# Re-spacing of the vector engine's work between the search links, with the attention finish split into single links, and a matching reorder of the scalar engine's step

A Trainium2 kernel in raw Bass, reviewed for correctness before it was run.

## The reference

~~~python
import numpy as np
import jax
import jax.numpy as jnp
def _softmax(x, axis=-1):
    return jax.nn.softmax(x, axis=axis)
def _gelu(x):
    return jax.nn.gelu(x, approximate=True)
def _silu(x):
    return jax.nn.silu(x)
def _sigmoid(x):
    return jax.nn.sigmoid(x)
def _layernorm(x, axis=-1, eps=1e-5):
    m = jnp.mean(x, axis=axis, keepdims=True)
    v = jnp.var(x, axis=axis, keepdims=True)
    return (x - m) / jnp.sqrt(v + eps)
def _scatter_add(tgt, idx, src, axis=0):
    return tgt.at[idx].add(src)
def _segment_sum(src, seg, n):
    return jax.ops.segment_sum(src, seg, n)
kernel_name = 'mk_adj_resnorm_d2_adj_256_4e2169'
def setup_inputs(seed: int = 0):
    np.random.seed(seed)
    _w = jnp.asarray
    def _rec_inputs():
        import jax
        import jax.numpy as jnp
        _gk = jax.random.key(seed)
        x = -0.0005146 + 1 * jax.random.normal(jax.random.fold_in(_gk, 1), (8, 2048, 256), jnp.float32)
        _a = jax.random.bernoulli(jax.random.fold_in(_gk, 2), 0.0078125, (8, 2048, 2048))
        _a = jnp.logical_or(_a, jnp.swapaxes(_a, -1, -2))
        _a = jnp.logical_or(_a, jnp.eye(2048, dtype=bool))
        adj = _a.astype(jnp.int32)
        return x, adj
    x, adj = _rec_inputs()
    def _L0_gnn_setup():
        import jax, jax.numpy as jnp
        import numpy as np
        B, N, C, OUT, S = (4, 2048, 256, 256, 25)
        DENSITY = 0.008
        key = jax.random.key(seed)
        kA, kX, kW = jax.random.split(key, 3)
        A = jax.random.bernoulli(kA, DENSITY, (B, N, N)).astype(jnp.int32)
        X = jax.random.normal(kX, (B, N, C), dtype=jnp.float32)
        W = jax.random.normal(kW, (2 * C, OUT), dtype=jnp.float32) * np.float32(1.0 / np.sqrt(2 * C))
        b = jnp.zeros((OUT,), dtype=jnp.float32)
        return {'A': A, 'X': X, 'W': W, 'b': b}
    _L0_gnn_all = _L0_gnn_setup()
    _L0_gnn_in = {k: v for k, v in _L0_gnn_all.items() if k in ('W', 'b', )}
    del _L0_gnn_all
    def _L1_gnn_setup():
        import jax, jax.numpy as jnp
        import numpy as np
        B, N, D = (8, 1024, 256)
        H, HO = (4, 64)
        T = 5
        NEG = -1000000000.0
        EPS = 1e-06
        key = jax.random.key(seed)
        ks = jax.random.split(key, 6)
        nodes_embed = jax.random.normal(ks[0], (B, N, D), dtype=jnp.float32)
        node_adj = jax.random.randint(ks[1], (B, N, N), 0, T + 1)
        W = jax.random.normal(ks[2], (H, D, HO), dtype=jnp.float32) * (1.0 / np.sqrt(D))
        a_src = jax.random.normal(ks[3], (H, T, HO), dtype=jnp.float32) * 0.1
        a_dst = jax.random.normal(ks[4], (H, T, HO), dtype=jnp.float32) * 0.1
        bias = jnp.zeros((H, HO), dtype=jnp.float32)
        ln_gamma = jnp.ones((H, HO), dtype=jnp.float32)
        ln_beta = jnp.zeros((H, HO), dtype=jnp.float32)
        return {'nodes_embed': nodes_embed, 'node_adj': node_adj, 'W': W, 'a_src': a_src, 'a_dst': a_dst, 'bias': bias, 'ln_gamma': ln_gamma, 'ln_beta': ln_beta}
    _L1_gnn_all = _L1_gnn_setup()
    _L1_gnn_in = {k: v for k, v in _L1_gnn_all.items() if k in ('W', 'a_src', 'a_dst', 'bias', 'ln_gamma', 'ln_beta', )}
    del _L1_gnn_all
    return {
        "x": x,
        "adj": adj,
        "L0_gnn_W": _L0_gnn_in["W"],
        "L0_gnn_b": _L0_gnn_in["b"],
        "L1_gnn_W": _L1_gnn_in["W"],
        "L1_gnn_a_src": _L1_gnn_in["a_src"],
        "L1_gnn_a_dst": _L1_gnn_in["a_dst"],
        "L1_gnn_bias": _L1_gnn_in["bias"],
        "L1_gnn_ln_gamma": _L1_gnn_in["ln_gamma"],
        "L1_gnn_ln_beta": _L1_gnn_in["ln_beta"],
    }
def reference(x, adj, L0_gnn_W, L0_gnn_b, L1_gnn_W, L1_gnn_a_src, L1_gnn_a_dst, L1_gnn_bias, L1_gnn_ln_gamma, L1_gnn_ln_beta):
    import jax
    import jax.numpy as jnp
    def _L0_gnn_ref(A, X, W, b):
        import jax, jax.numpy as jnp
        import numpy as np
        B, N, C, OUT, S = (4, 2048, 256, 256, 25)
        DENSITY = 0.008
        mask = A != 0
        neg_inf = jnp.float32(-jnp.inf)
        pri = -jnp.arange(N, dtype=jnp.float32)
        scores = jnp.where(mask, pri, neg_inf)
        vals, idx = jax.lax.top_k(scores, S)
        valid = vals > neg_inf
        feats = jax.vmap(lambda x, i: x[i])(X, idx)
        feats = jnp.where(valid[..., None], feats, neg_inf)
        agg = feats.max(axis=2)
        degree = mask.sum(axis=-1)
        agg = jnp.where((degree <= S)[..., None], jnp.maximum(agg, 0.0), agg)
        h = jnp.concatenate([X, agg], axis=-1)
        out = jax.nn.relu(jnp.einsum('bnf,fo->bno', h, W) + b)
        return out
    def _L1_gnn_ref(nodes_embed, node_adj, W, a_src, a_dst, bias, ln_gamma, ln_beta):
        import jax, jax.numpy as jnp
        import numpy as np
        B, N, D = (8, 1024, 256)
        H, HO = (4, 64)
        T = 5
        NEG = -1000000000.0
        EPS = 1e-06
        h = jnp.einsum('bnd,hde->bhne', nodes_embed, W)
        e_src = jnp.einsum('bhne,hte->bhtn', h, a_src)
        e_dst = jnp.einsum('bhne,hte->bhtn', h, a_dst)
        n_types = a_src.shape[1]
        weight = jnp.zeros(h.shape[:2] + (h.shape[2], h.shape[2]), dtype=h.dtype)
        for t in range(n_types):
            mask = (node_adj == t + 1).astype(h.dtype)[:, None]
            weight = weight + mask * (e_src[:, :, t, :, None] + e_dst[:, :, t, None, :])
        weight = jax.nn.leaky_relu(weight, negative_slope=0.01)
        weight = jnp.where(node_adj[:, None] == 0, NEG, weight)
        attention = jax.nn.softmax(weight, axis=-1)
        dst = jnp.einsum('bhij,bhje->bhie', attention, h) + bias[None, :, None, :]
        out = jax.nn.relu(dst) + h
        mu = out.mean(axis=-1, keepdims=True)
        var = out.var(axis=-1, keepdims=True)
        out = (out - mu) / jnp.sqrt(var + EPS) * ln_gamma[None, :, None, :] + ln_beta[None, :, None, :]
        b, hh, n, e = out.shape
        return out.transpose(0, 2, 1, 3).reshape(b, n, hh * e)
    x = _layernorm(x + _L0_gnn_ref(adj, x, L0_gnn_W, L0_gnn_b), axis=-1)
    x = _layernorm(x + _L1_gnn_ref(x, adj, L1_gnn_W, L1_gnn_a_src, L1_gnn_a_dst, L1_gnn_bias, L1_gnn_ln_gamma, L1_gnn_ln_beta), axis=-1)
    return x
_drawn_inputs = setup_inputs
def setup_inputs(seed=0):
    import zlib
    import numpy as np
    out = dict(_drawn_inputs(seed))
    spreads = {'L0_gnn_b': (0.0, 0.1),
     'L1_gnn_bias': (0.0, 0.1),
     'L1_gnn_ln_gamma': (1.0, 0.2),
     'L1_gnn_ln_beta': (0.0, 0.1)}
    factors = {'L1_gnn_a_src': 3.118}
    for name, (base, spread) in spreads.items():
        noise = np.random.default_rng([zlib.crc32(name.encode()), seed]).standard_normal(out[name].shape)
        drawn = base * np.exp(spread * noise) if base else spread * noise
        out[name] = jnp.asarray(drawn.astype(out[name].dtype))
    for name, factor in factors.items():
        out[name] = (out[name] * factor).astype(out[name].dtype)
    return out
~~~

## The kernel before

This version passed the check below.

Parts that the change does not touch are left out, as marked.

~~~python
from contextlib import ExitStack
import concourse.bass as bass
from concourse import mybir
ALU = mybir.AluOpType
ACT = mybir.ActivationFunctionType
AX = mybir.AxisListType
F32 = mybir.dt.float32
F16 = mybir.dt.float16
BF16 = mybir.dt.bfloat16
I32 = mybir.dt.int32
U32 = mybir.dt.uint32
U8 = mybir.dt.uint8
P = 128
B, N, C = 8, 2048, 256
HEADS, HO = 4, 64
HW = HO + 1
S = 25
JT = N // P
TILES = B * JT
QT = 4
IB = QT * P
QUADS = TILES // QT
BQ = JT // QT
RING = 6
WORD = 16
WORDS = N // WORD
WPT = P // WORD
NIB = 4
TOP = 32
CH = 5
CR = S // CH
FIRST = S + 1
HALF = JT // 2
UNITS = JT * 2
US = UNITS // QT
UVB = 4
BIG = 3.0e38
FIN = QT * (BQ + 1)
LN0_EPS = 1e-5
HEAD_EPS = 1e-6
LEAK = 0.01
class Quad:
    def __init__(self, eng, q, first, last):
        self.eng, self.q, self.first, self.last, self.par = eng, q, first, last, first // BQ % 2
    def on(self, u, lag):
        here = [0 <= QT * q + u - lag < TILES for q in (self.first, self.last)]
        assert here[0] == here[1]
# ... lines 48 to 80 left out
def after(quad, u, ahead):
    return quad.q + (u + ahead) // QT, (u + ahead) % QT
class Chain:
    def __init__(self, eng, sem, between=None):
        self.eng, self.sem, self.n, self.between = eng, sem, 0, between
    def then(self, instruction):
# ... lines 87 to 90 left out
        self.eng.wait_ge(self.sem, self.n)
    def end(self):
        self.eng.sem_clear(self.sem)
def layers_program(nc, x, adj, w0, b0, w1, a_src, a_dst, bias1, gamma, beta,
                   c_id16, c_id32, c_pack, c_wordkey, c_nib, c_mask, c_col, c_base, out):
# ... lines 96 to 98 left out
    xh_dram = nc.dram_tensor("xh_dram", (B * N, 2 * C), F32).ap()
    r_dram = nc.dram_tensor("r_dram", (HEADS, B * N), F32).ap()
# ... lines 101 to 103 left out
    with ctx:
        def sb(name, shape, dt):
            return ctx.enter_context(nc.sbuf_tensor(name, shape, dt))
        def ps(name, shape, dt):
            return ctx.enter_context(nc.psum_tensor(name, shape, dt))
        def sem(name):
            return ctx.enter_context(nc.semaphore(name))
# ... lines 111 to 120 left out
        wcat = sb("wcat", [P, 2, C + 2 * HEADS], F32)
        bias_b = sb("bias_b", [P, C], F32)
        gamma_b = sb("gamma_b", [P, C], F32)
        beta_b = sb("beta_b", [P, C], F32)
        eps0 = sb("eps0", [P, 1], F32)
        eps1 = sb("eps1", [P, 1], F32)
# ... lines 127 to 134 left out
        topi = sb("topi", [P, FIRST], I32)
        part = sb("part", [P, FIRST, NIB], I32)
        high = sb("high", [P, FIRST], I32)
        value = sb("value", [P, FIRST, NIB], F32)
# ... lines 139 to 160 left out
        rden = sb("rden", [P, QT, HEADS], F32)
        dst = sb("dst", [P, QT, C], F32)
        xr = sb("xr", [P, QT, C], F32)
        sth = sb("sth", [P, QT * HEADS, 6], F32)
        mvh = sb("mvh", [P, QT * HEADS, 2], F32)
        sdh = sb("sdh", [P, QT * HEADS], F32)
        rsh = sb("rsh", [P, QT * HEADS], F32)
        stf = sb("stf", [P, QT, 6], F32)
        mvf = sb("mvf", [P, QT, 2], F32)
# ... lines 170 to 224 left out
        s_x1load = sem("s_x1load")
        s_fin = sem("s_fin")
        s_mvh = sem("s_mvh")
        s_sdh = sem("s_sdh")
# ... lines 229 to 232 left out
        consts = [(id16[:], c_id16), (id32[:], c_id32), (pack[:], c_pack), (wordkey[:], c_wordkey),
                  (nibkey[:], c_nib), (bitmask[:], c_mask), (colkey[:], c_col),
                  (w0_sb[:], w0.rearrange("(c p) o -> p c o", p=P)),
                  (b0_sb[:], b0.rearrange("(a n) -> a n", a=1)),
                  (bias_b[:], bias1.rearrange("h e -> (h e)").partition_broadcast(P)),
                  (gamma_b[:], gamma.rearrange("h e -> (h e)").partition_broadcast(P)),
                  (beta_b[:], beta.rearrange("h e -> (h e)").partition_broadcast(P)),
                  (rowbase[:], c_base),
                  (dst[:, 0, :].rearrange("p (h e) -> p h e", h=HEADS), a_src[:, 0, :].partition_broadcast(P)),
                  (dst[:, 1, :].rearrange("p (h e) -> p h e", h=HEADS), a_dst[:, 0, :].partition_broadcast(P)),
                  (wcat[:, 0, 0:C].rearrange("p (h e) -> p h e", h=HEADS), w1.rearrange("h (c p) e -> p c h e", p=P)[:, 0]),
                  (wcat[:, 1, 0:C].rearrange("p (h e) -> p h e", h=HEADS), w1.rearrange("h (c p) e -> p c h e", p=P)[:, 1])]
        CONST = 16 * len(consts)
        block = ctx.enter_context(nc.Block())
        @block.sync
        def _(sp):
# ... lines 249 to 253 left out
            def step(quad, u):
                s, p = QT * quad.q + u, u % 2
                if quad.on(u, -2):
                    for v in quad.reach(lambda q: QT * q + u + 2):
                        sp.wait_ge(s_mask, v)
                        sp.sem_inc(s_go["sp"], 1)
                    sp.dma_start(adj_sb[:], adj_rows[bass.ds((s + 2) * P, P), :]).then_inc(s_adj, 16)
                if quad.on(u, 0):
                    for v in quad.reach(lambda q: QT * q + u - 1):
                        sp.wait_ge(s_r0, v)
                        sp.sem_inc(s_go["sp"], 1)
                    sp.dma_start(xt[p][:], x_rows[bass.ds(s * P, P), :]).then_inc(s_x[p], 16)
                if quad.on(u, 2):
                    for v in quad.reach(lambda q: QT * q + u - 1):
                        sp.wait_ge(s_proj, v)
                        sp.sem_inc(s_go["sp"], 1)
                    sp.dma_start(xh_dram[bass.ds((s - 2) * P, P), :], xh[p][:].rearrange("p a c -> p (a c)")).then_inc(s_xhst[p], 16)
                    sp.dma_start(r_dram[:, bass.ds((s - 2) * P, P)], er[p][:]).then_inc(s_rst[p], 16)
                if u == 1 and quad.on(u, QT * BQ - QT):
                    m = quad.q - BQ + 1
                    for o in range(2):
# ... lines 275 to 282 left out
                    sp.dma_start(dst_rb, src_rb).then_inc(s_rb, 16)
                fin = quad.on(u, FIN)
                if u == 0 and quad.on(u, FIN + QT):
                    for v in quad.reach(lambda q: q - BQ - 1):
                        sp.wait_ge(s_out, v)
                        sp.sem_inc(s_go["sp"], 1)
                    sp.dma_start(out_blocks[:, bass.ds((quad.q - BQ - 2) * QT, QT), :], xr[:]).then_inc(s_st, 16)
                if fin and u == 0:
                    for v in quad.reach(lambda q: 16 * (q - BQ - 1)):
                        sp.wait_ge(s_st, v)
                        sp.sem_inc(s_go["sp"], 1)
                    for o in range(2):
                        for v in quad.reach(lambda q: 32 * (q - BQ)):
                            sp.wait_ge(s_xhst[o], v)
                            sp.sem_inc(s_go["sp"], 1)
                    sp.dma_start(xr[:], xh_blocks[:, bass.ds((quad.q - BQ - 1) * QT, QT), C:2 * C]).then_inc(s_hload, 16)
                if fin and u == 2:
                    for v in quad.reach(lambda q: q - BQ):
                        sp.wait_ge(s_hused, v)
                        sp.sem_inc(s_go["sp"], 1)
                    sp.dma_start(xr[:], xh_blocks[:, bass.ds((quad.q - BQ - 1) * QT, QT), 0:C]).then_inc(s_x1load, 16)
            run_quads(sp, step)
            sp.wait_ge(s_st, 16 * QUADS)
# ... lines 306 to 309 left out
        def _(pool):
            def step(quad, u):
                if not quad.on(u, 0):
                    return
                p = u % 2
# ... lines 315 to 327 left out
        def _(act):
            act.wait_ge(s_const, CONST)
            act.wait_ge(s_setup, 1)
            def mask(quad, u, g_of):
                for v in quad.reach(lambda q: 16 * (QT * q + u + g_of + 1)):
                    act.wait_ge(s_adj, v)
                for v in quad.reach(lambda q: 2 * (QT * q + u + g_of)):
                    act.wait_ge(s_T, v)
                nc.scalar.activation(mask_sb[:], adj_sb[:], ACT.Sign).then_inc(s_mask, 1)
            def transposed(quad, u, g_of):
                qg, ug = after(quad, u, g_of)
                for hf in range(2):
                    for v in quad.reach(lambda q: 2 * (QT * q + u + g_of) + hf + 1):
                        act.wait_ge(s_T, v)
                    for v in quad.reach(lambda q: QT * q + u + g_of):
                        act.wait_ge(s_key, v)
                    src = pT[hf][:, :].rearrange("p (j i) -> p j i", i=P)
                    nc.scalar.activation(stage[:, hf * HALF:(hf + 1) * HALF, :], src, ACT.Square).then_inc(s_stage, 1)
                    for v in quad.reach(lambda q: q + (u + g_of) // QT + 1):
                        act.wait_ge(s_blk, v)
                    nc.scalar.activation(maskT[:, bass.ds(qg % RING * JT + hf * HALF, HALF), ug * P:(ug + 1) * P],
                                         src, ACT.Square).then_inc(s_ring, 1)
            def scaled(quad, u, n, ahead=0):
                ua = (u + ahead) % QT
                jt, hh, k = QT * ua + n // 2, n % 2, n % UVB
                qa = quad.q + (u + ahead) // QT
                if u + ahead < QT:
                    q_j = lambda h: qj[:, (1 - quad.par) * JT + jt, h:h + 1]
                else:
                    slot = (qa - BQ) // BQ % 2 * JT + jt
                    q_j = lambda h: qj[:, bass.ds(slot, 1), h:h + 1].rearrange("p a h -> p (a h)")
                for v in quad.reach(lambda q: UNITS * (q - BQ) + US * (u + ahead) + n - UVB + 1):
                    act.wait_ge(s_pe, v)
                    act.sem_inc(s_go["act"], 1)
                for i in range(2):
                    h = 2 * hh + i
                    last = nc.scalar.activation(uv[k][:, i, :], rb[:, bass.ds(qa % 2, 1), h, :].rearrange("p a i -> p (a i)"),
                                                ACT.Copy, scale=q_j(h))
                last.then_inc(s_v, 1)
            def scaled_units(quad, u, a, b):
                if quad.on(u, QT * BQ):
                    for n in range(a, b):
                        scaled(quad, u, n)
            def step(quad, u):
                next_attends = quad.on(u, QT * BQ - 1)
                if quad.on(u, QT * BQ) or next_attends:
                    act.wait_ge(s_proj, projected(quad, u))
                if quad.on(u, 1):
                    for v in quad.reach(lambda q: QT * q + u):
                        act.wait_ge(s_xaT, v)
                    for v in quad.reach(lambda q: QT * q + u - 1):
                        act.wait_ge(s_lin, v)
                    nc.scalar.activation(xaT[:, :, :], pA[:, :].rearrange("p (c i) -> p c i", c=4), ACT.Copy).then_inc(s_xaE, 1)
                if u == 0 and quad.on(u, FIN):
                    for v in quad.reach(lambda q: UNITS * (q - BQ)):
                        act.wait_ge(s_pe, v)
                    for v in quad.reach(lambda q: q - BQ - 1):
                        act.wait_ge(s_back, v)
                    for h in range(HEADS):
                        last = nc.scalar.activation(sT[:, h, :], acc[h][0:HW, :], ACT.Copy)
                    last.then_inc(s_sT, 1)
                scaled_units(quad, u, 2, 4)
                if quad.on(u, 1):
                    for v in quad.reach(lambda q: QT * q + u):
                        act.wait_ge(s_mv0, v)
                    nc.scalar.activation(sd0[:], mv0[:, 1:2], ACT.Sqrt, bias=eps0[:]).then_inc(s_sd0, 1)
                if u == 2 and quad.on(u, FIN):
                    for v in quad.reach(lambda q: q - BQ):
                        act.wait_ge(s_mvh, v)
                    nc.scalar.activation(sdh[:], mvh[:, :, 1], ACT.Sqrt, bias=eps1[:]).then_inc(s_sdh, 1)
                if quad.on(u, -2):
                    mask(quad, u, 2)
                scaled_units(quad, u, 4, 5)
                if quad.on(u, 1):
                    project(quad, u)
                scaled_units(quad, u, 5, 7)
                if quad.on(u, -2):
                    transposed(quad, u, 2)
                scaled_units(quad, u, 7, 8)
                if u == 3 and quad.on(u, FIN):
                    for v in quad.reach(lambda q: q - BQ):
                        act.wait_ge(s_mvf, v)
                    nc.scalar.activation(sdf[:], mvf[:, :, 1], ACT.Sqrt, bias=eps0[:]).then_inc(s_sdf, 1)
                if next_attends:
                    if u == QT - 1:
                        for v in quad.reach(lambda q: 16 * (q - BQ + 2)):
                            act.wait_ge(s_rb, v)
                            act.sem_inc(s_go["act"], 1)
                    scaled(quad, u, 0, 1)
                    scaled(quad, u, 1, 1)
            def project(quad, u):
                p = (u - 1) % 2
                qg, ug = after(quad, u, -1)
                for v in quad.reach(lambda q: QT * q + u):
                    act.wait_ge(s_x1T, v)
                nc.scalar.activation(x1T[:, :, :], p_x1T.rearrange("p (c i) -> p c i", c=2), ACT.Copy).then_inc(s_x1E, 1)
                for v in quad.reach(lambda q: QT * q + u):
                    act.wait_ge(s_h, v)
                for v in quad.reach(lambda q: UNITS * (q + (u - 1) // QT - BQ)):
                    act.wait_ge(s_pe, v)
                for v in quad.reach(lambda q: 16 * (2 * q + (u - 1) // 2)):
                    act.wait_ge(s_rst[p], v)
                t = qg // BQ % 2 * JT + qg % BQ * QT + ug
                nc.scalar.activation(dj[:], p_ed, ACT.Exp, scale=LEAK).then_inc(s_ed, 1)
                nc.scalar.activation(qj[:, bass.ds(t, 1), :], p_ed.unsqueeze(1), ACT.Exp, scale=1.0 - LEAK)
                nc.scalar.activation(er[p][:], p_es, ACT.Exp, scale=1.0 - LEAK)
                nc.scalar.activation(xh[p][:, 1, :], pB[:, 0:C], ACT.Copy)
                for v in quad.reach(lambda q: QT * q + u):
                    act.wait_ge(s_ed, v)
                nc.scalar.activation(hs[:, bass.ds(t, 1), :, HO], dj[:].unsqueeze(1), ACT.Copy)
                for h in range(HEADS):
                    last = nc.scalar.activation(hs[:, bass.ds(t, 1), h, 0:HO], pB[:, h * HO:(h + 1) * HO].unsqueeze(1), ACT.Copy,
                                                scale=dj[:, h:h + 1])
                last.then_inc(s_proj, 1)
            for g in range(2):
                mask(Quad(act, 0, 0, 0), 0, g)
                transposed(Quad(act, 0, 0, 0), 0, g)
            run_quads(act, step)
        @block.vector
        def _(dve):
            nc.vector.memset(ones_row[:], 1.0)
            nc.vector.memset(eps0[:], LN0_EPS)
            nc.vector.memset(eps1[:], HEAD_EPS).then_inc(s_rfree, CH)
            dve.wait_ge(s_const, CONST)
            for c in range(2):
                for k in range(2):
                    nc.vector.tensor_tensor(r0[:], wcat[:, c, 0:C], dst[:, k, :], ALU.mult).then_inc(s_wa, 1)
                    dve.wait_ge(s_wa, 4 * c + 2 * k + 1)
                    nc.vector.tensor_reduce(wcat[:, c, C + HEADS * k:C + HEADS * (k + 1)],
                                            r0[:].rearrange("p (h e) -> p h e", h=HEADS), axis=AX.X, op=ALU.add).then_inc(s_wa, 1)
                    dve.wait_ge(s_wa, 4 * c + 2 * k + 2)
            nc.vector.memset(r0[:, 0:1], 0.0).then_inc(s_blk, RING)
            nc.vector.memset(r0[:, 1:2], 0.0).then_inc(s_setup, 1)
            def top32(ch, keys):
                a, b = key_a[:, 0:keys], key_b[:, 0:keys]
                for k in range(0, TOP, 8):
                    ch.then(nc.vector.max(top[:, k:k + 8], a))
                    if k + 8 < TOP:
                        ch.then(nc.vector.match_replace(b, top[:, k:k + 8], a, 0.0))
                        a, b = b, a
            a3, b3 = (k[:, 0:FIRST * NIB].rearrange("p (t n) -> p t n", n=NIB) for k in (key_a, key_b))
            def search_words(quad, u, g_of, ch):
                for v in quad.reach(lambda q: QT * q + u + g_of + 1):
                    dve.wait_ge(s_key, v)
                ch.then(nc.vector.scalar_tensor_tensor(key_b[:], p_key, 0.0, wordkey[:], ALU.is_gt, ALU.mult))
                ch.then(nc.vector.tensor_tensor(key_a[:], p_key, key_b[:], ALU.add))
                nc.vector.memset(pad[:, 0:1], 0.0).then_inc(s_keyread, 1)
                top32(ch, WORDS)
            def search_nibbles(ch):
                ch.then(nc.vector.tensor_copy(topi[:], top[:, 0:FIRST]))
                nc.vector.tensor_scalar(high[:], topi[:], 10, (WORDS - 1) << 6, ALU.logical_shift_right, ALU.bitwise_and)
                for n in range(NIB):
                    last = nc.vector.tensor_scalar(part[:, :, n], topi[:], WORD - NIB * (n + 1), 15,
                                                   ALU.logical_shift_right, ALU.bitwise_and)
                ch.then(last)
                ch.then(nc.vector.tensor_tensor(value[:], high[:].unsqueeze(2).to_broadcast([P, FIRST, NIB]),
                                                nibkey[:].unsqueeze(1).to_broadcast([P, FIRST, NIB]), ALU.add))
                ch.then(nc.vector.scalar_tensor_tensor(b3, part[:], 0.0, value[:], ALU.is_gt, ALU.mult))
                ch.then(nc.vector.tensor_tensor(a3, part[:], b3, ALU.add))
                top32(ch, FIRST * NIB)
            def search_columns(quad, u, g_of, ch):
# ... lines 489 to 491 left out
                nc.vector.tensor_scalar(high[:], topi[:], 2, N - NIB, ALU.logical_shift_right, ALU.bitwise_and)
                ch.then(nc.vector.tensor_tensor(part[:], topi[:].unsqueeze(2).to_broadcast([P, FIRST, NIB]),
                                                bitmask[:].unsqueeze(1).to_broadcast([P, FIRST, NIB]), ALU.bitwise_and))
                ch.then(nc.vector.tensor_tensor(value[:], high[:].unsqueeze(2).to_broadcast([P, FIRST, NIB]),
                                                colkey[:].unsqueeze(1).to_broadcast([P, FIRST, NIB]), ALU.add))
                ch.then(nc.vector.scalar_tensor_tensor(a3, part[:], 0.0, value[:], ALU.is_gt, ALU.mult))
                top32(ch, FIRST * NIB)
                nc.vector.tensor_scalar(lim[p][:, 0:1], top[:, S:S + 1], 0.0, -BIG, ALU.is_gt, ALU.mult)
                nc.vector.tensor_scalar(lim[p][:, 1:2], top[:, 0:1], 0.0, BIG, ALU.is_gt, ALU.mult)
                ch.then(nc.vector.tensor_scalar(pad[:], top[:, 0:S], 0.0, top[:, 0:1], ALU.is_equal, ALU.mult))
                ch.then(nc.vector.tensor_tensor(pad[:], pad[:], top[:, 0:S], ALU.add))
                ch.then(nc.vector.tensor_scalar(pad[:], pad[:], 1.0, -1.0, ALU.max, ALU.mult))
                nc.vector.tensor_scalar(idx[p][:], pad[:], rowbase[:, bass.ds(g, 1)], None, ALU.add).then_inc(s_idx, 1)
                ch.end()
            def residual(quad, u, part):
                p = (u - 1) % 2
                if part == 0:
                    for v in quad.reach(lambda q: QT * q + u):
                        dve.wait_ge(s_lin, v)
                    nc.vector.scalar_tensor_tensor(r0[:], p_lin, 0.0, xt[p][:], ALU.max, ALU.add).then_inc(s_r0, 1)
                if part == 1:
                    for v in quad.reach(lambda q: QT * q + u):
                        dve.wait_ge(s_r0, v)
                    nc.vector.bn_stats(st0[:], r0[:]).then_inc(s_late, 1)
                if part == 2:
                    dve.wait_ge(s_late, 1)
                    nc.vector.bn_aggr(mv0[:], st0[:]).then_inc(s_late, 1)
                if part == 3:
                    dve.wait_ge(s_late, 2)
                    nc.vector.memset(tick[:, 5:6], 0.0).then_inc(s_mv0, 1)
            def norm0(quad, u, part):
                p = (u - 1) % 2
                if part == 0:
                    for v in quad.reach(lambda q: QT * q + u):
                        dve.wait_ge(s_sd0, v)
                    nc.vector.reciprocal(rs0[:], sd0[:]).then_inc(s_late, 1)
                if part == 1:
                    dve.wait_ge(s_late, 3)
                    dve.sem_clear(s_late)
                    for v in quad.reach(lambda q: 16 * (2 * q + (u - 1) // 2)):
                        dve.wait_ge(s_xhst[p], v)
                    for v in quad.reach(lambda q: QT * q + u - 2):
                        dve.wait_ge(s_x1T, v)
                    nc.vector.tensor_scalar(xh[p][:, 0, :], r0[:], mv0[:, 0:1], rs0[:], ALU.subtract, ALU.mult).then_inc(s_x1, 1)
            def masked(quad, u, n):
                jt, k = QT * u + n // 2, n % UVB
                for v in quad.reach(lambda q: UNITS * (q - BQ) + US * u + n + 1):
                    dve.wait_ge(s_v, v)
                m = maskT[:, bass.ds((quad.q - BQ) % RING * JT + jt, 1), :].to_broadcast([P, 2, IB])
                nc.vector.scalar_tensor_tensor(uv[k][:], uv[k][:], 1.0, m, ALU.max, ALU.mult).then_inc(s_u, 1)
                if u == QT - 1 and n == US - 1:
                    nc.vector.memset(tick[:, 4:5], 0.0).then_inc(s_blk, 1)
            def maximum(quad, u, c):
                if c == 1:
                    for v in quad.reach(lambda q: 16 * CR * (QT * q + u + 1)):
                        dve.wait_ge(s_rows[0], v)
                else:
                    for v in quad.reach(lambda q: CH * (QT * q + u + 1) + c):
                        dve.wait_ge(s_rfree, v)
                for v in quad.reach(lambda q: 16 * CR * (QT * q + u + 1)):
                    dve.wait_ge(s_rows[c], v)
                before = rows[:, 0, :] if c == 1 else rmax[:]
                nc.vector.tensor_tensor(rmax[:], before, rows[:, c, :], ALU.max).then_inc(s_rfree, 2 if c == 1 else 1)
            def aggregate(quad, u):
                for v in quad.reach(lambda q: CH * (QT * q + u + 2)):
                    dve.wait_ge(s_rfree, v)
                for v in quad.reach(lambda q: QT * q + u):
                    dve.wait_ge(s_xaT, v)
                ch = Chain(dve, s_maxc)
                ch.then(nc.vector.tensor_reduce(agg[:], rmax[:].rearrange("p (r f) -> p f r", f=C), axis=AX.X, op=ALU.max))
                nc.vector.tensor_scalar(agg[:], agg[:], lim[u % 2][:, 0:1], lim[u % 2][:, 1:2], ALU.max, ALU.min).then_inc(s_agg, 1)
                ch.end()
            def divide(quad):
                for v in quad.reach(lambda q: q - BQ):
                    dve.wait_ge(s_back, v)
                for v in quad.reach(lambda q: q - BQ - 1):
                    dve.wait_ge(s_out, v)
                ch = Chain(dve, s_norm)
                sums = [a[:, 0:HEADS * HW].rearrange("p (h e) -> p h e", h=HEADS) for a in acc]
                for i in range(QT):
                    last = nc.vector.reciprocal(rden[:, i, :], sums[i][:, :, HO])
                ch.then(last)
                for i in range(QT):
                    last = nc.vector.tensor_tensor(dst[:, i, :].rearrange("p (h e) -> p h e", h=HEADS), sums[i][:, :, 0:HO],
                                                   rden[:, i, :].unsqueeze(2).to_broadcast([P, HEADS, HO]), ALU.mult)
                ch.then(last)
                ch.end()
                nc.vector.memset(tick[:, 3:4], 0.0).then_inc(s_accfree, 1)
            heads = dst[:].rearrange("p i (h e) -> p (i h) e", h=HEADS)
            def per_head(a):
                return a.unsqueeze(2).to_broadcast([P, QT * HEADS, HO])
            def per_column(a):
                return a[:].unsqueeze(1).to_broadcast([P, QT, C])
            def finish(quad, u):
                ch = Chain(dve, s_fin)
                if u == 1:
                    ch.then(nc.vector.tensor_tensor(dst[:], dst[:], per_column(bias_b), ALU.add))
                    for v in quad.reach(lambda q: 16 * (q - BQ)):
                        dve.wait_ge(s_hload, v)
                    ch.then(nc.vector.scalar_tensor_tensor(dst[:], dst[:], 0.0, xr[:], ALU.max, ALU.add))
                    nc.vector.memset(tick[:, 0:1], 0.0).then_inc(s_hused, 1)
                    for h in range(QT * HEADS):
                        last = nc.vector.bn_stats(sth[:, h, :], heads[:, h, :])
                    ch.then(last)
                    for h in range(QT * HEADS):
                        last = nc.vector.bn_aggr(mvh[:, h, :], sth[:, h, :])
                    ch.then(last)
                    nc.vector.memset(tick[:, 1:2], 0.0).then_inc(s_mvh, 1)
                if u == 2:
                    ch.then(nc.vector.tensor_tensor(heads, heads, per_head(mvh[:, :, 0]), ALU.subtract))
                    for v in quad.reach(lambda q: q - BQ):
                        dve.wait_ge(s_sdh, v)
                    ch.then(nc.vector.reciprocal(rsh[:], sdh[:]))
                    ch.then(nc.vector.tensor_tensor(heads, heads, per_head(rsh[:]), ALU.mult))
                    ch.then(nc.vector.tensor_tensor(dst[:], dst[:], per_column(gamma_b), ALU.mult))
                    ch.then(nc.vector.tensor_tensor(dst[:], dst[:], per_column(beta_b), ALU.add))
                if u == 3:
                    for v in quad.reach(lambda q: 16 * (q - BQ)):
                        dve.wait_ge(s_x1load, v)
                    ch.then(nc.vector.tensor_tensor(dst[:], dst[:], xr[:], ALU.add))
                    for i in range(QT):
                        last = nc.vector.bn_stats(stf[:, i, :], dst[:, i, :])
                    ch.then(last)
                    for i in range(QT):
                        last = nc.vector.bn_aggr(mvf[:, i, :], stf[:, i, :])
                    ch.then(last)
                    nc.vector.memset(tick[:, 2:3], 0.0).then_inc(s_mvf, 1)
                if u > 0:
                    ch.end()
            def finish_rows(quad):
                ch = Chain(dve, s_fin)
                for v in quad.reach(lambda q: q - BQ):
                    dve.wait_ge(s_sdf, v)
                ch.then(nc.vector.reciprocal(rsf[:], sdf[:]))
                for i in range(QT):
                    last = nc.vector.tensor_scalar(xr[:, i, :], dst[:, i, :], mvf[:, i, 0:1], rsf[:, i:i + 1], ALU.subtract, ALU.mult)
                last.then_inc(s_out, 1)
                ch.end()
            LINKS = 35
            UNIT_AT = (2, 9, 12, 17, 24, 29)
            RESIDUAL_AT = (3, 4, 5, 6)
            DIVIDE_AT = 8
            NORM_AT = (14, 15)
            CHUNK_AT = (10, 19, 26)
            FINISH_AT = 21
            def step(quad, u):
                ahead, behind, att, gather, fin = (quad.on(u, lag) for lag in (-1, 1, QT * BQ, 0, FIN))
                def between(place):
                    if att and place in UNIT_AT:
                        masked(quad, u, 1 + UNIT_AT.index(place))
                    if behind and place in RESIDUAL_AT:
                        residual(quad, u, RESIDUAL_AT.index(place))
                    if fin and u == 0 and place == DIVIDE_AT:
                        divide(quad)
                    if behind and place in NORM_AT:
                        norm0(quad, u, NORM_AT.index(place))
                    if gather and place in CHUNK_AT:
                        maximum(quad, u, 1 + CHUNK_AT.index(place))
                    if fin and place == FINISH_AT:
                        finish(quad, u)
                if att:
                    masked(quad, u, 0)
                if ahead:
                    search = Chain(dve, s_topk, between)
                    search_words(quad, u, 1, search)
                    search_nibbles(search)
                    search_columns(quad, u, 1, search)
                    assert search.n == LINKS
                else:
                    for place in range(1, LINKS + 1):
                        between(place)
                if gather:
                    maximum(quad, u, CH - 1)
                    aggregate(quad, u)
                if att:
                    masked(quad, u, US - 1)
                if fin and u == QT - 1:
                    finish_rows(quad)
            search = Chain(dve, s_topk)
            search_words(Quad(dve, 0, 0, 0), 0, 0, search)
            search_nibbles(search)
            search_columns(Quad(dve, 0, 0, 0), 0, 0, search)
            run_quads(dve, step)
        @block.tensor
        def _(pe):
            pe.wait_ge(s_const, CONST)
            pe.wait_ge(s_setup, 1)
            def transpose_mask(quad, u, g_of):
                for v in quad.reach(lambda q: QT * q + u + g_of + 1):
                    pe.wait_ge(s_mask, v)
                for hf in range(2):
                    for v in quad.reach(lambda q: 2 * (QT * q + u + g_of - 1) + hf + 1):
                        pe.wait_ge(s_ring, v)
                    for j in range(HALF):
                        jt = hf * HALF + j
                        last = nc.tensor.transpose(pT[hf][:, j * P:(j + 1) * P], mask_sb[:, jt * P:(jt + 1) * P], id16[:])
                    last.then_inc(s_T, 1)
            def pack_words(quad, u, g_of):
                for v in quad.reach(lambda q: 2 * (QT * q + u + g_of + 1)):
                    pe.wait_ge(s_stage, v)
                for v in quad.reach(lambda q: QT * q + u + g_of):
                    pe.wait_ge(s_keyread, v)
                for v in quad.reach(lambda q: QT * q + u + g_of - 2):
                    pe.wait_ge(s_proj, v)
                for jt in range(JT):
                    last = nc.tensor.matmul(p_key[:, jt * WPT:(jt + 1) * WPT], stage[:, jt, :], pack[:], start=True, stop=True)
                last.then_inc(s_key, 1)
            def back(quad):
                for v in quad.reach(lambda q: q - BQ):
                    pe.wait_ge(s_sT, v)
                for i in range(QT):
                    for h in range(HEADS):
                        last = nc.tensor.transpose(acc[i][:, h * HW:(h + 1) * HW], sT[:, h, i * P:(i + 1) * P], id32[0:HW, 0:HW])
                last.then_inc(s_back, 1)
            def product0(quad, u):
# ... lines 707 to 711 left out
                for v in quad.reach(lambda q: QT * q + u - 1):
                    pe.wait_ge(s_proj, v)
                if quad.on(u, -1):
                    for v in quad.reach(lambda q: QT * q + u + 2):
                        pe.wait_ge(s_keyread, v)
# ... lines 717 to 739 left out
            def attend(quad, u, a, b):
                if not quad.on(u, QT * BQ):
                    return
                for n in range(a, b):
# ... lines 744 to 751 left out
            def step(quad, u):
                if quad.on(u, 1):
                    product0(quad, u)
                if u == 0 and quad.on(u, FIN):
                    back(quad)
                if quad.on(u, QT * BQ):
                    if u == 0:
                        for v in quad.reach(lambda q: q - BQ):
                            pe.wait_ge(s_accfree, v)
                    pe.wait_ge(s_proj, projected(quad, u))
                attend(quad, u, 0, 4)
                if quad.on(u, 1):
                    product1(quad, u)
                attend(quad, u, 4, 6)
                if quad.on(u, -2):
                    transpose_mask(quad, u, 2)
                attend(quad, u, 6, 7)
                if quad.on(u, -2):
                    pack_words(quad, u, 2)
                attend(quad, u, 7, 8)
# ... lines 772 to 775 left out
def constants():
# ... lines 777 to 780 left out
    rows = lambda v, dt: np.tile(np.asarray(v, dt)[None, :], (P, 1))
# ... lines 782 to 791 left out
_INS = ['x', 'adj', 'L0_gnn_W', 'L0_gnn_b', 'L1_gnn_W', 'L1_gnn_a_src', 'L1_gnn_a_dst', 'L1_gnn_bias',
        'L1_gnn_ln_gamma', 'L1_gnn_ln_beta']
_OUTS = [((B, N, C), 'float32')]
def kernel(**inputs):
# ... lines 796 to 802 left out
    for name in _INS:
        a = _np.ascontiguousarray(inputs[name])
        arrays[f"in_{name}_dram"] = a
        args.append(nc.dram_tensor(f"in_{name}_dram", a.shape, _mybir.dt.from_np(a.dtype), kind="ExternalInput").ap())
    for name, (a, dt) in constants().items():
# ... lines 808 to 810 left out
        args.append(nc.dram_tensor(f"const_{name}_dram", a.shape, dt, kind="ExternalInput").ap())
    for i, (shape, dtype) in enumerate(_OUTS):
        dt = _mybir.dt.from_np(_np.dtype(dtype))
        args.append(nc.dram_tensor(f"out_{i}_dram", shape, dt, kind="ExternalOutput").ap())
# ... lines 815 to 818 left out
~~~

## The change

The finish of an attention quad used to run as one waiting chain at a single place of the search, so the vector engine stalled on each of its links. The change cuts it into `finish_heads`, `finish_norm` and `finish_sums`, whose parts are issued one at a time between search links so that each part's latency is hidden by other work. The places of the attention units, gather maxima, residual, divide and norm are re-spaced to suit. On the scalar engine the mask is computed before the square roots, and attention unit 5 is scaled before the projection, so that neither waits behind work it does not need.

~~~diff
--- before.py
+++ after.py
@@ -386,22 +386,22 @@
                     for h in range(HEADS):
                         last = nc.scalar.activation(sT[:, h, :], acc[h][0:HW, :], ACT.Copy)
                     last.then_inc(s_sT, 1)
                 scaled_units(quad, u, 2, 4)
+                if quad.on(u, -2):
+                    mask(quad, u, 2)
                 if quad.on(u, 1):
                     for v in quad.reach(lambda q: QT * q + u):
                         act.wait_ge(s_mv0, v)
                     nc.scalar.activation(sd0[:], mv0[:, 1:2], ACT.Sqrt, bias=eps0[:]).then_inc(s_sd0, 1)
                 if u == 2 and quad.on(u, FIN):
                     for v in quad.reach(lambda q: q - BQ):
                         act.wait_ge(s_mvh, v)
                     nc.scalar.activation(sdh[:], mvh[:, :, 1], ACT.Sqrt, bias=eps1[:]).then_inc(s_sdh, 1)
-                if quad.on(u, -2):
-                    mask(quad, u, 2)
-                scaled_units(quad, u, 4, 5)
+                scaled_units(quad, u, 4, 6)
                 if quad.on(u, 1):
                     project(quad, u)
-                scaled_units(quad, u, 5, 7)
+                scaled_units(quad, u, 6, 7)
                 if quad.on(u, -2):
                     transposed(quad, u, 2)
                 scaled_units(quad, u, 7, 8)
                 if u == 3 and quad.on(u, FIN):
@@ -581,44 +581,69 @@
             def per_head(a):
                 return a.unsqueeze(2).to_broadcast([P, QT * HEADS, HO])
             def per_column(a):
                 return a[:].unsqueeze(1).to_broadcast([P, QT, C])
-            def finish(quad, u):
-                ch = Chain(dve, s_fin)
-                if u == 1:
-                    ch.then(nc.vector.tensor_tensor(dst[:], dst[:], per_column(bias_b), ALU.add))
+            def finish_heads(quad, part):
+                if part == 0:
+                    nc.vector.tensor_tensor(dst[:], dst[:], per_column(bias_b), ALU.add).then_inc(s_fin, 1)
+                if part == 1:
+                    dve.wait_ge(s_fin, 1)
                     for v in quad.reach(lambda q: 16 * (q - BQ)):
                         dve.wait_ge(s_hload, v)
-                    ch.then(nc.vector.scalar_tensor_tensor(dst[:], dst[:], 0.0, xr[:], ALU.max, ALU.add))
+                    nc.vector.scalar_tensor_tensor(dst[:], dst[:], 0.0, xr[:], ALU.max, ALU.add).then_inc(s_fin, 1)
+                if part == 2:
+                    dve.wait_ge(s_fin, 2)
                     nc.vector.memset(tick[:, 0:1], 0.0).then_inc(s_hused, 1)
                     for h in range(QT * HEADS):
                         last = nc.vector.bn_stats(sth[:, h, :], heads[:, h, :])
-                    ch.then(last)
+                    last.then_inc(s_fin, 1)
+                if part == 3:
+                    dve.wait_ge(s_fin, 3)
                     for h in range(QT * HEADS):
                         last = nc.vector.bn_aggr(mvh[:, h, :], sth[:, h, :])
-                    ch.then(last)
+                    last.then_inc(s_fin, 1)
+                if part == 4:
+                    dve.wait_ge(s_fin, 4)
+                    dve.sem_clear(s_fin)
                     nc.vector.memset(tick[:, 1:2], 0.0).then_inc(s_mvh, 1)
-                if u == 2:
-                    ch.then(nc.vector.tensor_tensor(heads, heads, per_head(mvh[:, :, 0]), ALU.subtract))
+            def finish_norm(quad, part):
+                if part == 0:
+                    nc.vector.tensor_tensor(heads, heads, per_head(mvh[:, :, 0]), ALU.subtract).then_inc(s_fin, 1)
+                if part == 1:
                     for v in quad.reach(lambda q: q - BQ):
                         dve.wait_ge(s_sdh, v)
-                    ch.then(nc.vector.reciprocal(rsh[:], sdh[:]))
-                    ch.then(nc.vector.tensor_tensor(heads, heads, per_head(rsh[:]), ALU.mult))
-                    ch.then(nc.vector.tensor_tensor(dst[:], dst[:], per_column(gamma_b), ALU.mult))
-                    ch.then(nc.vector.tensor_tensor(dst[:], dst[:], per_column(beta_b), ALU.add))
-                if u == 3:
+                    nc.vector.reciprocal(rsh[:], sdh[:]).then_inc(s_fin, 1)
+                if part == 2:
+                    dve.wait_ge(s_fin, 2)
+                    nc.vector.tensor_tensor(heads, heads, per_head(rsh[:]), ALU.mult).then_inc(s_fin, 1)
+                if part == 3:
+                    dve.wait_ge(s_fin, 3)
+                    nc.vector.tensor_tensor(dst[:], dst[:], per_column(gamma_b), ALU.mult).then_inc(s_fin, 1)
+                if part == 4:
+                    dve.wait_ge(s_fin, 4)
+                    nc.vector.tensor_tensor(dst[:], dst[:], per_column(beta_b), ALU.add).then_inc(s_fin, 1)
+                if part == 5:
+                    dve.wait_ge(s_fin, 5)
+                    dve.sem_clear(s_fin)
+            def finish_sums(quad, part):
+                if part == 0:
                     for v in quad.reach(lambda q: 16 * (q - BQ)):
                         dve.wait_ge(s_x1load, v)
-                    ch.then(nc.vector.tensor_tensor(dst[:], dst[:], xr[:], ALU.add))
+                    nc.vector.tensor_tensor(dst[:], dst[:], xr[:], ALU.add).then_inc(s_fin, 1)
+                if part == 1:
+                    dve.wait_ge(s_fin, 1)
                     for i in range(QT):
                         last = nc.vector.bn_stats(stf[:, i, :], dst[:, i, :])
-                    ch.then(last)
+                    last.then_inc(s_fin, 1)
+                if part == 2:
+                    dve.wait_ge(s_fin, 2)
                     for i in range(QT):
                         last = nc.vector.bn_aggr(mvf[:, i, :], stf[:, i, :])
-                    ch.then(last)
+                    last.then_inc(s_fin, 1)
+                if part == 3:
+                    dve.wait_ge(s_fin, 3)
+                    dve.sem_clear(s_fin)
                     nc.vector.memset(tick[:, 2:3], 0.0).then_inc(s_mvf, 1)
-                if u > 0:
-                    ch.end()
             def finish_rows(quad):
                 ch = Chain(dve, s_fin)
                 for v in quad.reach(lambda q: q - BQ):
                     dve.wait_ge(s_sdf, v)
@@ -627,14 +652,14 @@
                     last = nc.vector.tensor_scalar(xr[:, i, :], dst[:, i, :], mvf[:, i, 0:1], rsf[:, i:i + 1], ALU.subtract, ALU.mult)
                 last.then_inc(s_out, 1)
                 ch.end()
             LINKS = 35
-            UNIT_AT = (2, 9, 12, 17, 24, 29)
-            RESIDUAL_AT = (3, 4, 5, 6)
-            DIVIDE_AT = 8
-            NORM_AT = (14, 15)
-            CHUNK_AT = (10, 19, 26)
-            FINISH_AT = 21
+            UNIT_AT = (2, 4, 12, 17, 23, 29)
+            CHUNK_AT = (6, 19, 26)
+            RESIDUAL_AT = (7, 8, 9, 10)
+            DIVIDE_AT = 11
+            NORM_AT = (15, 16)
+            FINISH_AT = (20, 22, 24, 27, 28, 30)
             def step(quad, u):
                 ahead, behind, att, gather, fin = (quad.on(u, lag) for lag in (-1, 1, QT * BQ, 0, FIN))
                 def between(place):
                     if att and place in UNIT_AT:
@@ -646,10 +671,10 @@
                     if behind and place in NORM_AT:
                         norm0(quad, u, NORM_AT.index(place))
                     if gather and place in CHUNK_AT:
                         maximum(quad, u, 1 + CHUNK_AT.index(place))
-                    if fin and place == FINISH_AT:
-                        finish(quad, u)
+                    if fin and place in FINISH_AT and u > 0:
+                        (finish_heads, finish_norm, finish_sums)[u - 1](quad, FINISH_AT.index(place))
                 if att:
                     masked(quad, u, 0)
                 if ahead:
                     search = Chain(dve, s_topk, between)
~~~

## The check

The check is the build for the chip, then a run in the instruction-level simulator with its race detector on. The run must end, and the outputs must be finite and agree with the reference within bounds. The ways it can end:

A. it passes
B. a data race: two accesses to the same memory (SBUF, PSUM or DRAM) that nothing orders, a PSUM bank conflict among them
C. a semaphore race: a wait that different increments can meet, or an increment or clear that is not ordered with a wait and can change what the wait sees
D. deadlock or hang: instructions wait on each other for ever, whether the build finds the cycle, the simulator stops, or the run times out
E. NaN or inf turns up in an output or on the way
F. wrong values: finite, but they differ from the reference by more than the check allows
G. a read of memory that was never written or still holds another tile's data, or an access out of bounds
H. the build refuses the kernel: no space, an operand or instruction that the hardware rules do not allow, or a check of the builder such as low-precision accumulation
I. the chip stops the program with an error

## The review, before the run

**`s_fin` counts.** All increments, waits and clears are on the vector queue.
- `finish_heads` (u=1): parts 0 to 3 take it to 1, 2, 3, 4. Part 4 waits for 4, then clears.
- `finish_norm` (u=2): the subtract makes 1 and the reciprocal makes 2 without a wait between, but they share no data. Part 2 waits for 2, which needs both. Parts 3 and 4 wait for 3 and 4, and part 5 waits for 5 and clears.
- `finish_sums` (u=3): 1, 2, 3, then wait and clear.
- `finish_rows` therefore starts its `Chain(dve, s_fin)` at zero.

`FINISH_AT` has six places, all at most 35, so every clear is reached, also in the `else` loop without a search. Parts 5 of heads and 4 to 5 of sums are no-ops.

**`dst`, `xr`, `mvh`, `mvf`.**
- `s_hused` follows `dve.wait_ge(s_fin, 2)`, so the read of `xr` is complete before SP loads x1 over it.
- `s_mvh` follows the wait for 4, after all 16 `bn_aggr`. `s_mvf` follows the wait for 3.
- The u=3 add reads a `dst` that part 5 of u=2 waited for.
- `divide` still waits for `s_out` before rewriting `dst`.
- The order of arithmetic is the same, so the numerics are unchanged.

**Interleaving with the search.** The parts touch `dst`, `xr`, `sth`, `mvh`, `sdh`, `rsh`, `stf`, `mvf` and `tick`, and read `bias_b`, `gamma_b` and `beta_b`. The search touches keys, `p_key`, `top`, `topi`, `high`, `part`, `value`, `pad`, `lim` and `idx`, and reads the constants `bitmask` and `rowbase`, so nothing overlaps the link in flight. The function argument `part` shadows the tensor of that name, but no finish function uses the tensor. The link count is 9+12+14 = 35, matching `LINKS`.

**Deadlock, u=0.**
- Unit 2 (place 4) now precedes the divide (place 11). Its `scaled(2)` needs `s_pe` of only US*u-1, which is the previous step's work. On ACT it follows the `xaT` and `sT` copies.
- Those copies need PE `product0`, which waits at most for `s_keyread`, issued just after place 2.
- `back` then feeds the divide, `s_accfree` releases PE, and units 0 and 1 let `scaled(4)` and `scaled(5)` go. Unit 4 is needed only at place 17.

**Deadlock, `scaled(5)` before `project`.** It needs PE unit 1, whose mask is at place 2. PE runs units 0 to 3 before `product1`, and unit 3's mask is at place 12. `project` needs `s_x1` from place 16, which needs `s_sd0`, which needs `s_mv0` from place 10. `scaled(6)` follows `project`, and its mask is at 29. No cycle appears.

**`mask` before the roots.** It waits for `s_T` at 2(s+2), which are PE transposes of the previous step, and for `s_adj` of tile s+2. SP issues that load after `s_mask` ≥ s+2 and after finishing step s-1. The waits there reach back no further forward than earlier steps: `s_hused` from u=1 place 24 for the u=2 load, and `s_out` from the previous quad. `adj_sb` and `mask_sb` keep their guards.

**Roots.** ACT's `sdh` at u=2 needs `s_mvh` from u=1 place 28. `finish_norm` part 1 at place 22 waits for `sdh`, which ACT issues before `scaled(4)`. At u=3, `s_mvf` comes at place 27. ACT reaches `sdf` after `scaled(7)`, which needs PE unit 3, and `transposed`, which needs PE unit 5 (mask at place 23). `finish_rows` waits last.

**Gather.** `maximum(1)` at place 6 needs rows whose `idx` came from the previous step's search. `s_rfree` still gains 2+1+1+1 per tile, and `c=2` still waits for 5(s+1)+2. The pool's body is not shown, but it has no visible need of this step's residual.

**PSUM.** The divide reads `acc` after `s_back`, and PE waits for `s_accfree`. The residual reads `p_lin` after `s_lin`. The moved ACT instructions `mask` and `scaled` use only SBUF.

**`uv`, `qj`.** `scaled(5)` writes `uv[1]` after PE unit 1. It reads a `qj` tile covered by `projected(quad, u)` at the start of the step.

**Least trusted place.** The shared, repeatedly cleared `s_fin`, together with the u=0 order of unit 2, divide and `scaled(4..5)`. Both close when counted.

Chances: A 88%, B 3%, C 2%, D 4%, E 0.5%, F 1%, G 0.5%, H 0.5%, I 0.5%.

Forecast: A

## The result

The version passed the check.

## Which parts matter

Each of these was run through the same check:

- the change without its part at lines 390 to 390 (from `if quad.on(u, 1):`) of the kernel before: deadlocked ("DeadlockException: Deadlock detected! / simulate(): machine quiescent with 12 timeline(s) still parked — deadlock: /   core 0 I-11353: parked on SemWait { wait: SyncWait { sync_type: semaphore, id: 113, ant_name: Some("s_key"), wait_mode: sem_ge_imm, wait_value: Some(3), wait_reg: None }, receive_overhead_ns: 7 }")

## Why

**What the run with a part left out shows.** Line 390 of the earlier kernel is where `mask(quad, u, 2)` is inserted. Without that part the change still deletes the old call, so no step calls `mask` at all.

- The two calls before the loop leave `s_mask` at 2.
- At q=0, u=0, `transpose_mask(quad, u, 2)` on the tensor engine waits for `s_mask` ≥ 3, and only the missing call could give it. `pack_words`, which raises `s_key`, stands behind that wait.
- `search_words` with `g_of` = 1 asks for `s_key` ≥ 3 at q=0, u=1. This is the value in the tool message.
- `transposed` also asks for 3 at u=1, but the scalar engine stops earlier, at u=0, on `s_T` ≥ 5 with 4 given.

This is starvation, not a cycle. It shows that the deletion and the insertion belong together, not that the new place matters: both places passed.

**The mask's new place.** It waits for `s_T` at 2(s+2), which the previous step's transposes give. It also waits for the load of tile s+2, which SP issues once `s_mask` ≥ s+2, given one step earlier. Neither needs the square root it now precedes.

**Attention unit 2 at place 4.** In scalar-engine order, `scaled(2)` stands behind the `xaT` copy, and that copy waits for `s_xaT` from the tensor engine. The printed part of `product0` waits for `s_keyread` at s+2. In vector order that increment stands after link 2 of `search_words`, so before place 4. Unit 1 at place 2 is safe because its `scaled` ran at the end of the previous step. Unit 2 at place 2 would put the vector engine's wait ahead of its own `s_keyread`, and would hang if that wait precedes the `s_xaT` increment. Those lines are left out, and this was not run.

**The divide at place 11, u=0.** In vector order it precedes unit 4 at place 17. `scaled(4)` needs `s_pe` to count unit 0. The tensor engine holds unit 0 behind `s_accfree`, which the divide gives. A divide after place 17 would make the vector engine wait at unit 4 for something its own later instruction releases (not run).

**Unit 5 ahead of `project`.** `scaled(5)` needs units 0 and 1, whose masking stands before the search and at place 2. It overwrites `uv[1]`, which unit 1 has finished reading. `project` needs `product1`, which in tensor order follows units 0 to 3. The mask of unit 3 is at place 12 and `s_x1` at place 16. Unit 6, behind `project`, is needed only at place 29.

**The split finish.**

- `s_fin` runs 1 to 4, then 1 to 5, then 1 to 3, and each sequence ends in a wait for its last value and `dve.sem_clear(s_fin)`.
- The unwaited pair in `finish_norm` (subtract, reciprocal) shares no data, and the next wait asks for 2, so it needs both.
- `FINISH_AT` has six places and the longest function six parts. With five places the u=2 clear would be lost, and u=3 would pass its waits early (not run).
- `s_hused` comes after `dve.wait_ge(s_fin, 2)`, so SP cannot overwrite `xr` while the add still reads it.
- For u=2, `s_mvh` came from place 28 of u=1, and the scalar engine issues the `sdh` root ahead of `scaled(4)`. The wait at place 22 is therefore fed.

The arithmetic and its order are unchanged.

**Not settled.** No run isolates the new places, the split or the unit 5 move, and none shows whether the re-spacing saves time. The pool's body, most of `product0` and `attend`, all of `product1`, and the lines of `Chain.then` that place the `between` call are left out.

## On a chip

The pass leaves speed open. The check counts a PSUM bank conflict as a data race and reported none, but in the simulator; whether the re-spaced vector reads of `acc` and `p_lin` ever meet another engine in the same PSUM bank and quadrant on silicon was not run; the Trainium skill's page "PSUM — Partial Sum Buffer" says such a meeting raises an error and corrupts data, and the bank layout is in lines left out. That the split keeps a wait before each dependent link rests on the code, and that same-engine order alone does not protect a read after a write rests on the Trainium skill's page "VectorE: DVE Perf Modes".

## The review in hindsight

The forecast was right. The deciding step was the trace of u=0: "`back` then feeds the divide, `s_accfree` releases PE, and units 0 and 1 let `scaled(4)` and `scaled(5)` go. Unit 4 is needed only at place 17." Together with the `s_fin` count per function it closed the two places that the review trusted least.

One statement is too strong. The review says of `product0` that it "waits at most for `s_keyread`, issued just after place 2". The printed lines also show a wait on `s_proj`, and other lines are left out. The `s_proj` value belongs to the previous step, so the conclusion survives as far as the printed lines show, but the wait was not closed by name.

The sentence on SP, "The waits there reach back no further forward than earlier steps", names `s_hused` and `s_out` but not the other printed waits of SP's steps: `s_r0`, `s_proj`, `s_st` and `s_xhst`. Those are fed by earlier steps or by SP's own earlier DMAs, as far as the printed lines show, so the conclusion stands.

## What to carry to other kernels

When work is re-spaced across in-order queues, write down for each moved wait which instruction feeds it, and check that no link of the feeding path stands later in the waiter's own queue. When a call is moved, treat deletion and insertion as one edit: here the version with only the deletion starved the later consumers, and the tool message names a wait on `s_key`, which comes after `s_T` and `s_stage` in the path from the missing `s_mask`. When a waiting chain is cut into parts at fixed places, check that there are enough places to reach the final wait and clear, and that each dependent part keeps its wait, since the Trainium skill's page "VectorE: DVE Perf Modes" says same-engine order alone does not protect a read after a write.
